# A change to a kernel

A Trainium2 kernel in raw Bass. Each change is traced through the code before it is run; then its result is given, and at the end why.

## The inputs

From the reference program:

~~~python
kernel_name = 'mk_sandwich_d1_jaxref_r4_0dc602'
_drawn_inputs = setup_inputs
def setup_inputs(seed: int=0):
    np.random.seed(seed)
    _w = jnp.asarray
    def _L0_attn_setup():
        import jax, jax.numpy as jnp
        import numpy as np
        D_MODEL = 256
        NUM_HEADS = 16
        D_K = D_MODEL // NUM_HEADS
        B, S = (4, 512)
        key = jax.random.key(seed)
        k1, k2, k3 = jax.random.split(key, 3)
        x = jax.random.normal(k1, (B, S, D_MODEL), dtype=jnp.float32)
        w_qkv = jax.random.normal(k2, (3, NUM_HEADS, D_K, D_MODEL), dtype=jnp.float32) / np.sqrt(D_MODEL)
        w_o = jax.random.normal(k3, (D_MODEL, D_MODEL), dtype=jnp.float32) / np.sqrt(D_MODEL)
        return {'x': x, 'w_qkv': w_qkv, 'w_o': w_o}
    _L0_attn_in = _L0_attn_setup()
    def _L0_ffn_setup():
        import jax, jax.numpy as jnp
        import numpy as np
        D_MODEL, D_FF, RANK = (256, 1024, 64)
        B, S = (4, 1024)
        key = jax.random.key(seed)
        ks = jax.random.split(key, 7)
        return {'x': jax.random.normal(ks[0], (B, S, D_MODEL), dtype=jnp.float32), 'U1': jax.random.normal(ks[1], (D_MODEL, RANK), dtype=jnp.float32) * 0.02, 'V1': jax.random.normal(ks[2], (RANK, D_FF), dtype=jnp.float32) * 0.02, 'b1': jnp.zeros((D_FF,), dtype=jnp.float32), 'U2': jax.random.normal(ks[3], (D_FF, RANK), dtype=jnp.float32) * 0.02, 'V2': jax.random.normal(ks[4], (RANK, D_MODEL), dtype=jnp.float32) * 0.02, 'b2': jnp.zeros((D_MODEL,), dtype=jnp.float32)}
    _L0_ffn_in = _L0_ffn_setup()
    _d = {'L0_attn_x': _L0_attn_in['x'], 'L0_attn_w_qkv': _L0_attn_in['w_qkv'], 'L0_attn_w_o': _L0_attn_in['w_o'], 'L0_ffn_U1': _L0_ffn_in['U1'], 'L0_ffn_V1': _L0_ffn_in['V1'], 'L0_ffn_b1': _L0_ffn_in['b1'], 'L0_ffn_U2': _L0_ffn_in['U2'], 'L0_ffn_V2': _L0_ffn_in['V2'], 'L0_ffn_b2': _L0_ffn_in['b2']}
    _x0 = _d['L0_attn_x']
    _d['L0_attn_x'] = jax.random.normal(jax.random.fold_in(jax.random.key(seed), 1), (8, 1024, 256), dtype=_x0.dtype)
    del _x0
    return _d
def setup_inputs(seed=0):
    import zlib
    import numpy as np
    out = dict(_drawn_inputs(seed))
    spreads = {'L0_ffn_b1': (0.0, 0.1), 'L0_ffn_b2': (0.0, 0.1)}
    factors = {'L0_ffn_U1': 3.59, 'L0_ffn_V1': 3.605}
    for name, (base, spread) in spreads.items():
        noise = np.random.default_rng([zlib.crc32(name.encode()), seed]).standard_normal(out[name].shape)
        drawn = base * np.exp(spread * noise) if base else spread * noise
        out[name] = jnp.asarray(drawn.astype(out[name].dtype))
    for name, factor in factors.items():
        out[name] = (out[name] * factor).astype(out[name].dtype)
    return out
~~~

## The kernel

This version passes the check below. Lines that stand in the diff are not repeated here, as marked.

~~~python
from contextlib import ExitStack
# ... lines 2 to 8 stand in the diff
P = 128
DK = 16
QUAD = 4
# ... lines 12 to 18 stand in the diff
    H = D // DK
    RANK = u1.shape[1]
    FF = v1.shape[1]
    NT = S // P
    NC = S // CH
    TC = CH // P
    KD = D // P
    NF = FF // P
    NQ = H // QUAD
    HT = P // DK
    VW = DK + 1
    STEPS = [(c, kt) for c in range(NC) for kt in range(TC * (c + 1))]
    NS = len(STEPS)
    TOTAL = NQ * NS
    def width(k):
        c, kt = STEPS[k]
        first = max(c * CH, kt * P)
        return first, (c + 1) * CH - first
    def diagonal(k):
        c, kt = STEPS[k]
        return kt >= TC * c
    def diagonals(s):
        return sum(diagonal(t % NS) for t in range(s))
    UNITS = [(i, j) for i in range(NT) for j in range(QUAD)]
    SPREAD = 9
    _cols = [width(k)[1] for k in range(SPREAD)]
    _all = sum(i + 1 for i, j in UNITS)
    UNITS_AT, _n, _done = [], 0, 0
    for k in range(SPREAD):
        goal = _all * sum(_cols[:k + 1]) / sum(_cols)
        here = []
        while _n < len(UNITS) and (_done < goal - 0.5 or k == SPREAD - 1):
            here.append(UNITS[_n])
            _done += UNITS[_n][0] + 1
            _n += 1
        UNITS_AT.append(here)
    UNITS_AT += [[] for _ in range(NS - SPREAD)]
    NU = len(UNITS)
    ctx = ExitStack()
    def sb(name, shape, dt=F32):
        return ctx.enter_context(nc.sbuf_tensor(name, shape, dt))
    sems = []
    def sem(name):
        s = ctx.enter_context(nc.semaphore(name))
        sems.append(s)
        return s
    with ctx:
        wqkv = sb("wqkv", [P, KD, 3 * D])
        wo = sb("wo", [P, KD, D])
        u1s = sb("u1s", [P, KD, RANK])
        v1s = sb("v1s", [RANK, FF])
        b1s = sb("b1s", [P, NF])
        u2s = sb("u2s", [P, NF, RANK])
        v2s = sb("v2s", [2 * RANK, D])
        b2s = sb("b2s", [P, D])
        ident = sb("ident", [P, P])
        mask = sb("mask", [P, S], BF16)
# ... lines 76 to 88 stand in the diff
        xres = sb("xres", [P, NT, D])
        y = sb("y", [P, NT, D])
        x2T = sb("x2T", [P, KD, CH])
        lowT = sb("lowT", [RANK, CH])
        hid = sb("hid", [P, NF, CH])
        attT = hid[:, :, :].rearrange("p f n -> p (f n)")[:, 0:KD * S].rearrange("p (k n) -> p k n", k=KD)
        backT = sb("backT", [2 * RANK, CH])
        bst = sb("bst", [P, 4, TC, 6])
        mv = sb("mv", [P, 4, TC, 2])
        rstd = sb("rstd", [P, 4, TC])
        ps_max = ctx.enter_context(nc.psum_tensor("ps_max", [P, 2, S], F32))
        ps_st = ctx.enter_context(nc.psum_tensor("ps_st", [P, 2, CH], F32))
        ps_pv = ctx.enter_context(nc.psum_tensor("ps_pv", [P, CH], F32))
        ps_side = ctx.enter_context(nc.psum_tensor("ps_side", [P, CH], F32))
        w_loaded = sem("w_loaded")
        consts_set = sem("consts_set")
        xin_loaded = [sem(f"xin_loaded{c}") for c in range(NC)]
        xres_loaded = sem("xres_loaded")
        max_full = sem("max_full")
        max_read = sem("max_read")
        st_full = sem("st_full")
        exp_done = sem("exp_done")
        masked = sem("masked")
        pv_done = sem("pv_done")
# ... lines 113 to 122 stand in the diff
        mrow_set = sem("mrow_set")
# ... lines 124 to 130 stand in the diff
            at = [[] for _ in range(TOTAL + 2)]
            at[0] += [("v", 0), ("v", 1)]
            at[3] += [("v", 2)]
            at[4] += [("v", 3)]
            for g in range(NQ):
                if g < NQ - 1 or nxt:
                    at[NS * g + SPREAD] += [("m", g)]
                at[NS * g + 6] += [("o", g, 0)]
                at[min(NS * (g + 1) + 1, TOTAL)] += [("o", g, 1)]
            if prev:
                at[1] += [("attT", 0, 0), ("attT", 0, 1)]
                at[2] += [("attT", 1, 0), ("attT", 1, 1)]
                for w in range(4):
                    at[4 + w] += [("wo", w)]
                slot = 12
                for c in range(NC):
                    for job in ffn(c):
                        at[slot] += [job]
                        slot += 1
            if nxt:
                for n, job in enumerate([("xT", c, kt) for c in range(NC) for kt in range(KD)]):
                    at[8 + n] += [job]
                for n, job in enumerate(way_in(0)):
                    at[12 + n] += [job]
                for n, job in enumerate(way_in(1)):
                    at[27 + 2 * n] += [job]
            return at
        def ffn(c):
            return ([("x2T", c, kt) for kt in range(KD)] + [("low", c)]
                    + [("hid", c, f) for f in range(NF)] + [("back", c), ("res", c, 0), ("res", c, 1)])
        def stats_at(prev, nxt):
            t = []
            if nxt:
                t += [(3, 0, 0), (5, 0, 1)]
            if prev:
                t += [(6, 1, 0), (8, 1, 1), (9, 2, 0), (10, 2, 1), (26, 3, 0), (40, 3, 1)]
            return sorted(t)
        def norms_at(prev, nxt):
            t = []
# ... lines 170 to 176 stand in the diff
        def block(b, prev, main, nxt, at, stats, norms, units_at):
            place = number(at)
            last = len(at)
            def m_jobs_before(n):
                return sum(1 for j in list(place)[:n] if j[0] == "m")
            def pe_program(pe):
                unit = 0
                def scores_for_max(g, i, j):
# ... lines 185 to 196 stand in the diff
                    g, k = divmod(s, NS)
                    c, kt = STEPS[k]
                    q0, n = width(k)
# ... lines 200 to 208 stand in the diff
                    q0, n = width(k)
                    pe.wait_ge(exp_done, QUAD * (s + 1))
                    if diagonal(k):
                        pe.wait_ge(masked, diagonals(s + 1))
                    if kt == 0 and NC * g + c >= 1:
                        pe.wait_ge(acc_read, NC * g + c)
                    if g == 0 and kt % 2 == 0:
                        pe.wait_ge(side_free, place[("v", kt // 2)] + 1)
                    for j in range(QUAD):
                        h = QUAD * g + j
                        mm = nc.tensor.matmul(ps_pv[32 * j:32 * j + 32, q0 - c * CH:q0 - c * CH + n],
                                              vaug[:, kt, h * VW:h * VW + 32], prob[:, s % RING, j, 0:n],
                                              start=(kt == 0), stop=(kt == TC * (c + 1) - 1))
                    mm.then_inc(pv_done, 1)
                def job(what, *a):
                    n = place[(what, *a)]
                    if n:
                        pe.wait_ge(side_free, n)
                    mm = None
                    if what in ("xT", "attT", "x2T"):
                        c, kt = a
                        if what == "attT":
# ... lines 231 to 237 stand in the diff
                    elif what == "qk":
                        tile, which, c = a
                        col = which * D + tile * P
                        for kt in range(KD):
                            mm = nc.tensor.matmul(ps_side[:, :], wqkv[:, kt, col:col + P],
                                                  xnT[:, kt, c * CH:(c + 1) * CH], start=(kt == 0), stop=(kt == KD - 1))
                    elif what in ("v", "wo"):
                        w, = a
                        src, wt, col = (xnT, wqkv, 2 * D) if what == "v" else (attT, wo, 0)
                        for t in range(2):
                            for kt in range(KD):
                                t0 = (2 * w + t) * P
                                mm = nc.tensor.matmul(ps_side[:, t * D:(t + 1) * D], src[:, kt, t0:t0 + P],
                                                      wt[:, kt, col:col + D], start=(kt == 0), stop=(kt == KD - 1))
                    elif what == "m":
                        pe.wait_ge(max_read, NU * (m_jobs_before(n) + 1))
                        mm = nc.tensor.transpose(ps_side[0:QUAD * NT, 0:P], rmax[:, :], ident[:, :])
                    elif what == "o":
                        g, c = a
                        pe.wait_ge(acc_read, NC * g + c + 1)
                        for t in range(TC):
                            mm = nc.tensor.transpose(ps_side[:, t * P:(t + 1) * P],
                                                     oacc[:, c, t * P:(t + 1) * P], ident[:, :])
                    elif what == "low":
                        c, = a
                        for kt in range(KD):
                            mm = nc.tensor.matmul(ps_side[0:RANK, :], u1s[:, kt, :], x2T[:, kt, :],
                                                  start=(kt == 0), stop=(kt == KD - 1))
                    elif what == "hid":
                        c, f = a
                        mm = nc.tensor.matmul(ps_side[:, :], v1s[:, f * P:(f + 1) * P], lowT[:, :], start=True, stop=True)
                    elif what == "back":
                        c, = a
                        pe.wait_ge(gelu_done, c + 1)
                        for f in range(NF):
                            r = RANK * (f % 2)
                            mm = nc.tensor.matmul(ps_side[r:r + RANK, :], u2s[:, f, :], hid[:, f, :],
                                                  start=(f < 2), stop=(f >= NF - 2))
                    elif what == "res":
                        c, w = a
                        for t in range(2):
                            t0 = (2 * w + t) * P
                            mm = nc.tensor.matmul(ps_side[:, t * D:(t + 1) * D], backT[:, t0:t0 + P], v2s[:, :],
                                                  start=True, stop=True)
                    mm.then_inc(side_full, 1)
                for s in range(last):
                    if main and s < TOTAL:
                        g, k = divmod(s, NS)
                        units = units_at[s]
                        g_next = (g + 1) % NQ
                        if k == 0 and units:
                            if g_next in (0, NQ - 1):
                                pe.wait_ge(stacked[g_next], 16 * STACK_DMAS)
                        if k == 0 and g >= 1:
                            pe.wait_ge(mrow_set, 16 * MROW_DMAS * g)
                        done = 0
                        for j in range(QUAD):
                            scores(s, j)
                            upto = len(units) * (j + 1) // QUAD
                            for i, jj in units[done:upto]:
                                scores_for_max(g_next, i, jj)
                            done = upto
                        if s >= 1:
                            times_v(s - 1)
                    elif main and s == TOTAL:
                        times_v(TOTAL - 1)
                    elif not main:
                        if units_at[s]:
                            pe.wait_ge(stacked[0], 16 * STACK_DMAS)
                        for i, jj in units_at[s]:
                            scores_for_max(0, i, jj)
                    for j in at[s]:
                        job(*j)
            def act_program(act):
                highs = 0
                def exponentials(s):
                    g, k = divmod(s, NS)
                    _, n = width(k)
                    if s >= RING:
                        act.wait_ge(pv_done, s - RING + 1)
                    for j in range(QUAD):
                        u = QUAD * s + j
                        act.wait_ge(st_full, u + 1)
                        nc.scalar.activation(prob[:, s % RING, j, 0:n], ps_st[:, u % 2, 0:n], ACT.Exp,
                                             scale=float(DK) ** -0.5).then_inc(exp_done, 1)
                def outputs(s):
                    g, k = divmod(s, NS)
                    c, kt = STEPS[k]
                    if kt != TC * (c + 1) - 1:
                        return
                    act.wait_ge(pv_done, s + 1)
                    if g:
                        act.wait_ge(side_full, place[("o", g - 1, c)] + 1)
                    nc.scalar.activation(oacc[:, c, :], ps_pv[:, :], ACT.Copy).then_inc(acc_read, 1)
                def job(what, *a):
                    nonlocal highs
                    n = place[(what, *a)]
                    if what in ("o", "res"):
                        return
                    act.wait_ge(side_full, n + 1)
                    if what in ("xT", "attT", "x2T"):
                        c, kt = a
                        dst = {"xT": xnT, "attT": attT, "x2T": x2T}[what]
                        c0 = 0 if what == "x2T" else c * CH
# ... lines 342 to 349 stand in the diff
                    elif what == "v":
                        w, = a
                        nc.scalar.activation(
                            vaug[:, 2 * w:2 * w + 2, 0:H * VW].rearrange("p t (h e) -> p t h e", e=VW)[:, :, :, 0:DK],
                            ps_side[:, :].rearrange("p (t h e) -> p t h e", t=2, e=DK), ACT.Copy).then_inc(side_free, 1)
                    elif what == "wo":
                        w, = a
                        nc.scalar.activation(y[:, 2 * w:2 * w + 2, :].rearrange("p t d -> p (t d)"), ps_side[:, :],
                                             ACT.Copy).then_inc(side_free, 1)
                    elif what == "m":
                        before = m_jobs_before(n)
                        if before:
                            act.wait_ge(mrow_set, 16 * MROW_DMAS * before)
                        nc.scalar.activation(mrow[:, 0, :], ps_side[0:QUAD * NT, 0:P], ACT.Copy,
                                             scale=-1.0).then_inc(high_done, 1)
                        highs += 1
                    elif what == "low":
                        nc.scalar.activation(lowT[:, :], ps_side[0:RANK, :], ACT.Copy).then_inc(side_free, 1)
                    elif what == "hid":
                        c, f = a
                        nc.scalar.activation(hid[:, f, :], ps_side[:, :], ACT.Identity,
                                             bias=b1s[:, f:f + 1]).then_inc(side_free, 1)
                        if f == NF - 1:
                            act.wait_ge(side_free, n + 1)
                            flat = hid[:, :, :].rearrange("p f n -> p (f n)")
                            nc.scalar.activation(flat, flat, ACT.Gelu_apprx_tanh).then_inc(gelu_done, 1)
                    elif what == "back":
                        nc.scalar.activation(backT[:, :], ps_side[:, :], ACT.Copy).then_inc(side_free, 1)
                for s in range(last):
                    if main and s < TOTAL:
                        exponentials(s)
                        if s >= 1:
                            outputs(s - 1)
                    elif main and s == TOTAL:
                        outputs(TOTAL - 1)
                    for j in at[s]:
                        job(*j)
            def dve_program(dve):
# ... lines 388 to 393 stand in the diff
                    ins.then_inc(dve_step, 1)
                    return steps
                def maxima(i, j):
                    nonlocal unit
                    dve.wait_ge(max_full, unit + 1)
                    keys = (i + 1) * P
                    nc.vector.tensor_tensor_reduce(
                        out=ps_max[:, unit % 2, 0:keys], in0=ps_max[:, unit % 2, 0:keys], in1=mask[:, S - keys:S], scale=1.0,
                        scalar=NEG, op0=ALU.add, op1=ALU.max,
                        accum_out=rmax[:, j * NT + i:j * NT + i + 1]).then_inc(max_read, 1)
                    unit += 1
                def statistics(n, c):
                    if n == 0:
                        dve.wait_ge(xin_loaded[c], 16)
                        src = xin
                    elif n == 1:
# ... lines 410 to 422 stand in the diff
                    for t in range(TC):
                        ins = nc.vector.bn_aggr(mv[:, n, t, :], bst[:, n, t, :])
# ... lines 425 to 446 stand in the diff
                        tiles = ps_side[:, :].rearrange("p (t j e) -> p t j e", t=TC, e=32)
                        at_ = step(nc.vector.reciprocal(rden[:, :, :], tiles[:, :, :, DK]))
                        dve.wait_ge(dve_step, at_)
                        nc.vector.tensor_tensor(
                            att[:, TC * c:TC * (c + 1), g * QUAD * DK:(g + 1) * QUAD * DK]
                            .rearrange("p t (j e) -> p t j e", e=DK),
                            tiles[:, :, :, 0:DK], rden[:, :, :].unsqueeze(3).to_broadcast([P, TC, QUAD, DK]),
                            ALU.mult).then_inc(side_free, 1)
                    elif what == "res":
                        c, w = a
                        dve.wait_ge(side_full, n + 1)
                        t0 = TC * c + 2 * w
                        nc.vector.tensor_tensor(y[:, t0:t0 + 2, :], ps_side[:, :].rearrange("p (t d) -> p t d", t=2),
                                                b2s[:, :].unsqueeze(1).to_broadcast([P, 2, D]),
                                                ALU.add).then_inc(side_free, 1)
                for s in range(last):
                    if s < len(units_at):
                        for i, j in units_at[s]:
# ... lines 465 to 470 stand in the diff
            def pool_program(pool):
                steps = 0
                def step(ins):
                    nonlocal steps
                    steps += 1
                    ins.then_inc(pool_step, 1)
                    return steps
                def mask_diagonal(s):
                    pool.wait_ge(exp_done, QUAD * (s + 1))
# ... lines 480 to 535 stand in the diff
                      .then_inc(xres_loaded, 16)
                if nxt:
                    bn = b + 1
                    for c in range(NC):
                        sl = slice(TC * c, TC * (c + 1))
                        src = x_b[bn] if isinstance(bn, int) else x_b[bass.ds(bn, 1)][0]
# ... lines 542 to 565 stand in the diff
                if main:
                    sp.wait_ge(stacked[NQ - 1], 16 * STACK_DMAS)
                if nxt:
                    for g in range(NQ - 1):
                        sp.wait_ge(stacked[g], 16 * STACK_DMAS)
                if ms:
                    sp.wait_ge(mrow_set, 16 * MROW_DMAS * ms)
                if prev:
                    sp.wait_ge(stored, 16 * NC)
            for s_ in sems:
                nc.sync.sem_clear(s_)
            nc.all_engine_barrier()
            with nc.Block() as blk:
                blk.tensor(pe_program)
                blk.scalar(act_program)
# ... lines 581 to 587 stand in the diff
                loads = [(wqkv, w_qkv_t.rearrange("(k p) m -> p k m", p=P)), (wo, w_o_t.rearrange("(k p) m -> p k m", p=P)),
                         (u1s, u1.rearrange("(k p) r -> p k r", p=P)), (v1s, v1), (b1s, b1_t),
                         (u2s, u2.rearrange("(f p) r -> p f r", p=P)),
                         (v2s[0:RANK, :], v2), (v2s[RANK:2 * RANK, :], v2),
                         (b2s, b2.partition_broadcast(P)), (ident, ident_in)]
                for dst, src in loads:
                    sp.dma_start(dst[:], src).then_inc(w_loaded, 16)
                sp.wait_ge(w_loaded, 16 * len(loads))
# ... lines 596 to 604 stand in the diff
            def _(pool):
                nc.gpsimd.memset(mask[:, :], 0.0).then_inc(consts_set, 1)
                pool.wait_ge(consts_set, 1)
# ... lines 608 to 616 stand in the diff
                g, k = divmod(s, NS)
                units_at.append(UNITS_AT[k] if g < NQ - 1 or nxt else [])
            block(b, prev, True, nxt, schedule(prev, nxt), stats_at(prev, nxt), norms_at(prev, nxt), units_at)
        full(0, False, True)
        with nc.Fori(1, B - 1) as b:
# ... lines 622 to 631 stand in the diff
    from concourse.bass_utils import run_bass_kernel_spmd
    x = np.ascontiguousarray(L0_attn_x)
    d = x.shape[-1]
    arrays = {
        "x": x,
        "w_qkv_t": np.ascontiguousarray(np.asarray(L0_attn_w_qkv).reshape(3 * d, d).T),
        "w_o_t": np.ascontiguousarray(np.asarray(L0_attn_w_o).T),
        "u1": np.ascontiguousarray(L0_ffn_U1),
        "v1": np.ascontiguousarray(L0_ffn_V1),
        "b1_t": np.ascontiguousarray(np.asarray(L0_ffn_b1).reshape(-1, P).T),
        "u2": np.ascontiguousarray(L0_ffn_U2),
        "v2": np.ascontiguousarray(L0_ffn_V2),
        "b2": np.ascontiguousarray(L0_ffn_b2),
        "ident_in": np.eye(P, dtype=np.float32),
    }
    nc = bacc.Bacc("TRN2", target_bir_lowering=False, num_devices=1)
    args = [nc.dram_tensor(n + "_dram", list(a.shape), mybir.dt.from_np(a.dtype), kind="ExternalInput").ap()
            for n, a in arrays.items()]
    out = nc.dram_tensor("out_dram", list(x.shape), F32, kind="ExternalOutput").ap()
    build(nc, *args, out)
    return run_bass_kernel_spmd(nc, [{n + "_dram": a for n, a in arrays.items()}], core_ids=[0]).results[0]["out_dram"]
~~~

## The check

Each version is built for the chip and then run in the instruction-level simulator with its race detector on. The run must end, and the outputs must be finite and agree with the reference within bounds. A version can fail by a data race, a semaphore race, a deadlock, NaN or inf, wrong values, a read of memory that it has not written, or a refusal by the build. The simulator fills memory that was never written with NaN and refuses most reads of bytes that still belong to an earlier tile.

## Change 1, to the kernel above

~~~diff
--- before.py
+++ after.py
@@ -2,7 +2,6 @@
 import concourse.bass as bass
 from concourse import mybir
 F32 = mybir.dt.float32
-F32R = mybir.dt.float32r
 BF16 = mybir.dt.bfloat16
 ALU = mybir.AluOpType
 ACT = mybir.ActivationFunctionType
@@ -12,7 +11,9 @@
 CH = 512
 EPS = 1e-5
 NEG = -3.0e38
-STACK = 3 * DK
+Q_PARTS = ((0, 3), (0, 2), (0, 1))
+K_PARTS = ((0, 3), (1, 2), (2, 1))
+STACK = 6 * DK
 RING = 3
 def build(nc, x, w_qkv_t, w_o_t, u1, v1, b1_t, u2, v2, b2, ident_in, out):
     B, S, D = x.shape
@@ -76,13 +77,14 @@
         mhalf = sb("mhalf", [P, NT])
         xin = sb("xin", [P, NT, D])
         xnT = sb("xnT", [P, KD, S])
-        parts = sb("parts", [P, 2, 2, S], F32R)
-        qst = sb("qst", [P, NQ, 2, S], F32R)
-        kst = sb("kst", [P, NQ, 2, S], F32R)
+        parts = sb("parts", [P, 2, 3, S], BF16)
+        rest = sb("rest", [P, 2, CH])
+        qst = sb("qst", [P, NQ, QUAD, S], BF16)
+        kst = sb("kst", [P, NQ, QUAD, S], BF16)
         vaug = sb("vaug", [P, NT, H * VW + DK])
         prob = sb("prob", [P, RING, QUAD, CH])
         rmax = sb("rmax", [P, QUAD * NT])
-        mrow = sb("mrow", [QUAD * NT, 2, P], F32R)
+        mrow = sb("mrow", [QUAD * NT, 2, P], BF16)
         oacc = sb("oacc", [P, 2, CH])
         rden = sb("rden", [P, TC, QUAD])
         att = sb("att", [P, NT, D])
@@ -113,10 +115,14 @@
         acc_read = sem("acc_read")
         side_full = sem("side_full")
         side_free = sem("side_free")
+        split_done = sem("split_done")
+        spilled = [sem(f"spilled{n}") for n in range(4)]
         high_done = sem("high_done")
         gelu_done = sem("gelu_done")
         stats_done = [sem(f"stats_done{n}") for n in range(4)]
+        root_done = [sem(f"root_done{n}") for n in range(4)]
         norm_done = [sem(f"norm_done{n}") for n in range(4)]
+        added = {n: sem(f"added{n}") for n in (1, 3)}
         dve_step = sem("dve_step")
         pool_step = sem("pool_step")
         stacked = [sem(f"stacked{g}") for g in range(NQ)]
@@ -124,7 +130,8 @@
         stored = sem("stored")
         x_b = x.rearrange("b (t p) d -> b p t d", p=P)
         out_b = out.rearrange("b (t p) d -> b p t d", p=P)
-        STACK_DMAS = QUAD * 6
+        scratch = nc.dram_tensor("parts_scratch", [2, 2, P, 3, S], BF16, kind="Internal").ap()
+        STACK_DMAS = 12
         def way_in(tile, later=()):
             return [("qk", tile, which, c) for which in range(2) for c in range(NC)]
         def schedule(prev, nxt):
@@ -170,7 +177,7 @@
             if nxt:
                 t += [(4, 0, 0), (6, 0, 1)]
             if prev:
-                t += [(7, 1, 0), (8, 1, 1), (10, 2, 0), (11, 2, 1), (27, 3, 0), (41, 3, 1)]
+                t += [(7, 1, 0), (9, 1, 1), (10, 2, 0), (11, 2, 1), (27, 3, 0), (41, 3, 1)]
             return sorted(t)
         def number(at):
             return {job: n for n, job in enumerate(j for jobs in at for j in jobs)}
@@ -185,12 +192,11 @@
                     nonlocal unit
                     if unit >= 2:
                         pe.wait_ge(max_read, unit - 1)
-                    r, p = 64 * (j % 2), j // 2
                     keys = (i + 1) * P
                     for k0 in range(0, keys, CH):
                         k1 = min(k0 + CH, keys)
-                        mm = nc.tensor.matmul(ps_max[:, unit % 2, k0:k1], qst[r:r + STACK, g, p, i * P:(i + 1) * P],
-                                              kst[r:r + STACK, g, p, k0:k1], start=True, stop=True)
+                        mm = nc.tensor.matmul(ps_max[:, unit % 2, k0:k1], qst[0:STACK, g, j, i * P:(i + 1) * P],
+                                              kst[0:STACK, g, j, k0:k1], start=True, stop=True)
                     mm.then_inc(max_full, 1)
                     unit += 1
                 def scores(s, j):
@@ -200,9 +206,8 @@
                     u = QUAD * s + j
                     if u >= 2:
                         pe.wait_ge(exp_done, u - 1)
-                    r, p = 64 * (j % 2), j // 2
-                    nc.tensor.matmul(ps_st[:, u % 2, 0:n], kst[r:r + STACK + 2, g, p, kt * P:(kt + 1) * P],
-                                     qst[r:r + STACK + 2, g, p, q0:q0 + n], start=True, stop=True).then_inc(st_full, 1)
+                    nc.tensor.matmul(ps_st[:, u % 2, 0:n], kst[:, g, j, kt * P:(kt + 1) * P],
+                                     qst[:, g, j, q0:q0 + n], start=True, stop=True).then_inc(st_full, 1)
                 def times_v(s):
                     g, k = divmod(s, NS)
                     c, kt = STEPS[k]
@@ -231,7 +236,7 @@
                             src, t0 = att, TC * c
                         else:
                             src, t0 = (xin if what == "xT" else y), TC * c
-                            pe.wait_ge(norm_done[0 if what == "xT" else 2], c + 1)
+                            pe.wait_ge(norm_done[0 if what == "xT" else 2], TC * (c + 1))
                         for t in range(TC):
                             mm = nc.tensor.transpose(ps_side[:, t * P:(t + 1) * P],
                                                      src[:, t0 + t, kt * P:(kt + 1) * P], ident[:, :])
@@ -342,8 +347,8 @@
                         nc.scalar.activation(dst[:, kt, c0:c0 + CH], ps_side[:, :], ACT.Copy).then_inc(side_free, 1)
                     elif what == "qk":
                         tile, which, c = a
-                        if (which, c) == (0, 0) and (tile or main):
-                            act.wait_ge(stacked[1 if tile else NQ - 1], 16 * STACK_DMAS)
+                        if tile:
+                            act.wait_ge(spilled[which], 16)
                         nc.scalar.activation(parts[:, which, 0, c * CH:(c + 1) * CH], ps_side[:, :],
                                              ACT.Copy).then_inc(high_done, 1)
                         highs += 1
@@ -388,6 +393,7 @@
                 unit = 0
                 steps = 0
                 highs = 0
+                rests = 0
                 def step(ins):
                     nonlocal steps
                     steps += 1
@@ -410,13 +416,13 @@
                         dve.wait_ge(side_free, place[("wo", 2 * c + 1)] + 1)
                         src = y
                     elif n == 2:
-                        dve.wait_ge(norm_done[1], c + 1)
+                        dve.wait_ge(added[1], TC * (c + 1))
                         src = xres
                     else:
                         dve.wait_ge(side_free, place[("res", c, 1)] + 1)
                         src = y
                     if c:
-                        dve.wait_ge(norm_done[n], c)
+                        dve.wait_ge(norm_done[n], TC * c)
                     for t in range(TC):
                         at_ = step(nc.vector.bn_stats(bst[:, n, t, :], src[:, TC * c + t, :]))
                     dve.wait_ge(dve_step, at_)
@@ -425,22 +431,33 @@
                         if t < TC - 1:
                             step(ins)
                     ins.then_inc(stats_done[n], 1)
+                def normalise(n, c):
+                    dve.wait_ge(root_done[n], c + 1)
+                    src = {0: xin, 1: y, 2: xres, 3: y}[n]
+                    dst = xin if n == 0 else y
+                    for t in range(TC):
+                        tt = TC * c + t
+                        nc.vector.tensor_scalar(dst[:, tt, :], src[:, tt, :], mv[:, n, t, 0:1],
+                                                rstd[:, n, t:t + 1], ALU.subtract, ALU.mult).then_inc(norm_done[n], 1)
                 def job(what, *a):
-                    nonlocal highs
+                    nonlocal highs, rests
                     n = place[(what, *a)]
                     if what == "qk":
                         tile, which, c = a
                         highs += 1
                         dve.wait_ge(high_done, highs)
-                        nc.vector.tensor_tensor(parts[:, which, 1, c * CH:(c + 1) * CH], ps_side[:, :],
-                                                parts[:, which, 0, c * CH:(c + 1) * CH].bitcast(F32),
+                        rests += 1
+                        if rests > 2:
+                            dve.wait_ge(split_done, rests - 2)
+                        nc.vector.tensor_tensor(rest[:, (rests - 1) % 2, :], ps_side[:, :],
+                                                parts[:, which, 0, c * CH:(c + 1) * CH],
                                                 ALU.subtract).then_inc(side_free, 1)
                     elif what == "m":
                         highs += 1
                         dve.wait_ge(high_done, highs)
                         nc.vector.scalar_tensor_tensor(
                             out=mrow[:, 1, :], in0=ps_side[0:QUAD * NT, 0:P], scalar=-1.0,
-                            in1=mrow[:, 0, :].bitcast(F32), op0=ALU.mult, op1=ALU.subtract).then_inc(side_free, 1)
+                            in1=mrow[:, 0, :], op0=ALU.mult, op1=ALU.subtract).then_inc(side_free, 1)
                     elif what == "o":
                         g, c = a
                         dve.wait_ge(side_full, n + 1)
@@ -465,6 +482,9 @@
                             maxima(i, j)
                     for j in at[s]:
                         job(*j)
+                    for when, n, c in norms:
+                        if when == s:
+                            normalise(n, c)
                     for when, n, c in stats:
                         if when == s:
                             statistics(n, c)
@@ -480,56 +500,66 @@
                     tile = prob[:, s % RING, :, 0:P]
                     nc.gpsimd.affine_select(out=tile, in_=tile, compare_op=ALU.is_ge, fill=0.0, base=0,
                                             pattern=[[0, QUAD], [1, P]], channel_multiplier=-1).then_inc(masked, 1)
-                def normalise(n, c):
+                def inverse_root(n, c):
                     pool.wait_ge(stats_done[n], c + 1)
-                    var = mv[:, n, :, 1]
-                    k = step(nc.gpsimd.tensor_scalar(rstd[:, n, :], var, EPS, None, ALU.add))
+                    k = step(nc.gpsimd.tensor_scalar(rstd[:, n, :], mv[:, n, :, 1], EPS, None, ALU.add))
                     pool.wait_ge(pool_step, k)
-                    k = step(nc.gpsimd.tensor_tensor(out=rstd[:, n, :], in0=rstd[:, n, :], in1=mhalf[:, 0:TC], op=ALU.pow))
-                    pool.wait_ge(pool_step, k)
+                    nc.gpsimd.tensor_tensor(out=rstd[:, n, :], in0=rstd[:, n, :], in1=mhalf[:, 0:TC],
+                                            op=ALU.pow).then_inc(root_done[n], 1)
+                def add_residual(n, c):
                     if n == 1 and c == 0:
                         pool.wait_ge(xres_loaded, 16)
-                    if n == 3:
-                        pass
-                    for t in range(TC):
-                        tt = TC * c + t
-                        src = {0: xin, 1: y, 2: xres, 3: y}[n]
-                        dst = {0: xin, 1: y, 2: y, 3: y}[n]
-                        ins = nc.gpsimd.tensor_scalar(dst[:, tt, :], src[:, tt, :], mv[:, n, t, 0:1],
-                                                      rstd[:, n, t:t + 1], ALU.subtract, ALU.mult)
-                        if n in (0, 2):
-                            if t < TC - 1:
-                                step(ins)
-                        else:
-                            k = step(ins)
-                    if n in (1, 3):
-                        pool.wait_ge(pool_step, k)
-                        dst = xres if n == 1 else y
-                        sl = slice(TC * c, TC * (c + 1))
-                        ins = nc.gpsimd.tensor_tensor(out=dst[:, sl, :], in0=y[:, sl, :], in1=xres[:, sl, :], op=ALU.add)
-                    ins.then_inc(norm_done[n], 1)
+                    dst = xres if n == 1 else y
+                    for t in range(TC * c, TC * (c + 1)):
+                        pool.wait_ge(norm_done[n], t + 1)
+                        nc.gpsimd.tensor_tensor(out=dst[:, t, :], in0=y[:, t, :], in1=xres[:, t, :],
+                                                op=ALU.add).then_inc(added[n], 1)
+                splits = 0
+                def split(which, c, n):
+                    nonlocal splits
+                    pool.wait_ge(side_free, n + 1)
+                    src = rest[:, splits % 2, :]
+                    sl = slice(c * CH, (c + 1) * CH)
+                    k = step(nc.gpsimd.tensor_copy(parts[:, which, 1, sl], src))
+                    pool.wait_ge(pool_step, k)
+                    nc.gpsimd.tensor_tensor(out=parts[:, which, 2, sl], in0=src, in1=parts[:, which, 1, sl],
+                                            op=ALU.subtract).then_inc(split_done, 1)
+                    splits += 1
                 for s in range(last):
                     if main and s < TOTAL and diagonal(s % NS):
                         mask_diagonal(s)
+                    for j in at[s]:
+                        if j[0] == "qk":
+                            split(j[2], j[3], place[j])
+                    for when, n, c in stats:
+                        if when == s:
+                            inverse_root(n, c)
                     for when, n, c in norms:
-                        if when == s:
-                            normalise(n, c)
-            def stack(sp, g):
-                for j in range(QUAD):
-                    src0 = (QUAD * (g % 2) + j) * DK
-                    r, p = 64 * (j % 2), j // 2
-                    for dst, which, order in ((qst, 0, (0, 1, 0)), (kst, 1, (0, 0, 1))):
-                        for n, part in enumerate(order):
-                            sp.dma_start(dst[r + n * DK:r + (n + 1) * DK, g, p, :].bitcast(F32),
-                                         parts[src0:src0 + DK, which, part, :].bitcast(F32)).then_inc(stacked[g], 16)
-            def max_rows(sp, g, count):
+                        if when == s and n in (1, 3):
+                            add_residual(n, c)
+            def spill(sp, tile):
+                for which in range(2):
+                    n = place[("qk", tile, which, NC - 1)]
+                    sp.wait_ge(side_free, n + 1)
+                    sp.wait_ge(split_done, sum(1 for j in list(place)[:n + 1] if j[0] == "qk"))
+                    sp.dma_start(scratch[tile, which], parts[:, which, :, :]).then_inc(spilled[2 * tile + which], 16)
+            def stack(sp, g, waits=True):
+                tile, h0 = g // 2, QUAD * (g % 2)
+                for dst, which, runs in ((qst, 0, Q_PARTS), (kst, 1, K_PARTS)):
+                    if waits:
+                        sp.wait_ge(spilled[2 * tile + which], 16)
+                    row = 0
+                    for first, count in runs:
+                        rows = scratch[tile, which, h0 * DK:(h0 + QUAD) * DK].rearrange("(j p) a n -> a p j n", p=DK)
+                        for n in range(count):
+                            part = first + n if which == 0 else K_PARTS.index((first, count))
+                            sp.dma_start(dst[row:row + DK, g, :, :], rows[part]).then_inc(stacked[g], 16)
+                            row += DK
+            def max_rows(sp, g):
                 sp.wait_ge(side_free, place[("m", g)] + 1)
-                gn = (g + 1) % NQ
-                for j in range(QUAD):
-                    r, p = 64 * (j % 2) + STACK, j // 2
-                    for part in range(2):
-                        sp.dma_start(qst[r + part:r + part + 1, gn, p, :].bitcast(F32).rearrange("a (i q) -> a i q", q=P),
-                                     mrow[NT * j:NT * (j + 1), part, :].bitcast(F32)).then_inc(mrow_set, 16)
+                for part in range(2):
+                    row = qst[STACK + part:STACK + part + 1, (g + 1) % NQ, :, :]
+                    sp.dma_start(row.rearrange("a j (i q) -> a (j i) q", q=P), mrow[:, part, :]).then_inc(mrow_set, 16)
             def sp_program(sp):
                 if prev:
                     sp.dma_start(xres[:, :, :], x_b[bass.ds(b - 1, 1)][0] if not isinstance(b, int) else x_b[b - 1])\
@@ -542,24 +572,32 @@
                         sp.dma_start(xin[:, sl, :], src[:, sl, :]).then_inc(xin_loaded[c], 16)
                 ms = 0
                 if main:
-                    stack(sp, NQ - 1)
+                    stack(sp, NQ - 1, waits=False)
                     for g in range(NQ):
+                        if nxt and g == 1:
+                            spill(sp, 0)
+                            stack(sp, 0)
                         if g < NQ - 1 or nxt:
-                            max_rows(sp, g, ms)
+                            max_rows(sp, g)
                             ms += 1
-                        if nxt and g < NQ - 1:
-                            sp.wait_ge(side_free, place[("qk", g // 2, 1, NC - 1)] + 1)
+                        if nxt and g == 1:
                             sp.wait_ge(st_full, QUAD * NS * (g + 1))
-                            stack(sp, g)
+                            stack(sp, 1)
+                        if nxt and g == 2:
+                            spill(sp, 1)
+                            sp.wait_ge(st_full, QUAD * NS * (g + 1))
+                            stack(sp, 2)
                 elif nxt:
-                    for g in range(NQ - 1):
-                        sp.wait_ge(side_free, place[("qk", g // 2, 1, NC - 1)] + 1)
-                        stack(sp, g)
-                    max_rows(sp, NQ - 1, ms)
+                    for tile in range(2):
+                        spill(sp, tile)
+                        stack(sp, 2 * tile)
+                        if tile == 0:
+                            stack(sp, 1)
+                    max_rows(sp, NQ - 1)
                     ms += 1
                 if prev:
                     for c in range(NC):
-                        sp.wait_ge(norm_done[3], c + 1)
+                        sp.wait_ge(added[3], TC * (c + 1))
                         sl = slice(TC * c, TC * (c + 1))
                         dst = out_b[b - 1] if isinstance(b, int) else out_b[bass.ds(b - 1, 1)][0]
                         sp.dma_start(dst[:, sl, :], y[:, sl, :]).then_inc(stored, 16)
@@ -581,7 +619,7 @@
                 blk.vector(dve_program)
                 blk.gpsimd(pool_program)
                 blk.sync(sp_program)
-        MROW_DMAS = 2 * QUAD
+        MROW_DMAS = 2
         with nc.Block() as blk:
             @blk.sync
             def _(sp):
@@ -596,9 +634,10 @@
             @blk.vector
             def _(dve):
                 nc.vector.memset(mhalf[:, :], -0.5)
-                for r in (32, 96):
-                    nc.vector.memset(kst[r:r + 32, :, :, :].bitcast(F32), 1.0)
-                    nc.vector.memset(qst[r:r + 32, :, :, :].bitcast(F32), 0.0)
+                nc.vector.memset(qst[STACK:P, :, :, :], 0.0)
+                nc.vector.memset(kst[STACK:P, :, :, :], 0.0).then_inc(dve_step, 1)
+                dve.wait_ge(dve_step, 1)
+                nc.vector.memset(kst[STACK:STACK + 2, :, :, :], 1.0)
                 nc.vector.memset(vaug[:, :, H * VW:], 0.0)
                 nc.vector.memset(vaug[:, :, 0:H * VW].rearrange("p t (h e) -> p t h e", e=VW)[:, :, :, DK], 1.0)
             @blk.gpsimd
@@ -608,9 +647,9 @@
                 tri = mask[:, S - P:S]
                 nc.gpsimd.affine_select(out=tri, in_=tri, compare_op=ALU.is_ge, fill=NEG, base=0,
                                         pattern=[[-1, P]], channel_multiplier=1)
-        at = [[("xT", c, kt) for c in range(NC) for kt in range(KD)], way_in(0), way_in(1), [], [("m", NQ - 1)]]
-        units = [[], [], [], UNITS, []]
-        block(-1, False, False, True, at, [(0, 0, 0), (0, 0, 1)], [(0, 0, 0), (0, 0, 1)], units)
+        at = [[], [], [("xT", c, kt) for c in range(NC) for kt in range(KD)], way_in(0), way_in(1), [], [("m", NQ - 1)]]
+        units = [[], [], [], [], [], UNITS, []]
+        block(-1, False, False, True, at, [(0, 0, 0), (0, 0, 1)], [(1, 0, 0), (1, 0, 1)], units)
         def full(b, prev, nxt):
             units_at = []
             for s in range(TOTAL):
@@ -622,10 +661,10 @@
             full(b, True, True)
         full(B - 1, True, False)
         at = [[("attT", c, kt) for c in range(NC) for kt in range(KD)] + [("wo", w) for w in range(4)]]
-        at += [ffn(0), [], ffn(1), []]
+        at += [[], [], [], ffn(0), [], ffn(1), []]
         block(B, True, False, False, at,
-              [(0, 1, 0), (0, 1, 1), (0, 2, 0), (0, 2, 1), (2, 3, 0), (4, 3, 1)],
-              [(0, 1, 0), (0, 1, 1), (0, 2, 0), (0, 2, 1), (2, 3, 0), (4, 3, 1)], [[] for _ in at])
+              [(0, 1, 0), (0, 1, 1), (2, 2, 0), (2, 2, 1), (4, 3, 0), (6, 3, 1)],
+              [(1, 1, 0), (1, 1, 1), (3, 2, 0), (3, 2, 1), (5, 3, 0), (7, 3, 1)], [[] for _ in at])
 def kernel(L0_attn_x, L0_attn_w_qkv, L0_attn_w_o, L0_ffn_U1, L0_ffn_V1, L0_ffn_b1, L0_ffn_U2, L0_ffn_V2, L0_ffn_b2):
     import numpy as np
     from concourse import bacc
~~~

### Trace

1. The diff, hunk by hunk.
- Constants: F32R goes, `Q_PARTS`/`K_PARTS` come, `STACK` is 96.
- SBUF: `parts`, `qst`, `kst`, `mrow` become bf16 and `rest` is new.
- Semaphores: `split_done`, `spilled[4]`, `root_done[4]`, `added{1,3}`.
- DRAM `scratch`; `STACK_DMAS = 12`; one entry of `norms_at` moves from 8 to 9.
- PE: `scores_for_max` reads rows 0:96, `scores` reads all 128 rows, and the `norm_done` target of "xT"/"x2T" becomes `TC * (c + 1)`.
- ACT: "qk" waits on `spilled[which]` for tile 1 only.
- DVE: `statistics` waits on `added[1]` and on `norm_done[n]` with `TC * c`; `normalise` moves here; "qk" writes `rest`.
- Pool: `inverse_root`, `add_residual`, `split`.
- SP: `spill`, a new `stack`, a new `max_rows`, a new order of calls, and the store waits on `added[3]`.
- Set-up: `MROW_DMAS = 2`, memsets of rows 96 to 127, new `at` and norms lists for the first and last blocks, and a new stats list for the last.

2. Space. Before, `parts` took 2·2·1024·4 = 16384 bytes per partition. Now it takes 2·3·1024·2 = 12288, and `rest` adds 2·512·4 = 4096. `qst` and `kst` stay at 4·4·1024·2 = 32768 each, and `mrow` shrinks by 512. There is no growth. The eleven new semaphores are few beside the 256 on the core, of which some are reserved.

3. Do the split products pair correctly? For q, `part = first + n` gives 0,1,2,0,1,0. For k, `K_PARTS.index((first, count))` gives 0,0,0,1,1,2. The pairs are q0k0, q1k0, q2k0, q0k1, q1k1, q0k2: every product of order two or less, once each. This makes 12 DMAs per group, equal to `STACK_DMAS`. `rows[part]` is [16, 4, 1024] and so is `dst[row:row + DK, g, :, :]`. Closed.

4. Rows 96 to 127. Both stacks are zeroed there, and `kst` rows 96 and 97 become 1.0 after `dve.wait_ge(dve_step, 1)`. `max_rows` fills `qst` rows 96 and 97: `mrow` has 32 partitions in the order j·8 + i, which matches `"a j (i q) -> a (j i) q"`. Each call issues two DMAs, so PE's wait is 32·g. Every one of the 128 rows is written before `scores` reads it.

5. Does `spill(sp, 1)` overwrite `scratch[1]` while `stack(sp, NQ - 1, waits=False)` reads it? NS is 12, and `way_in(1)` sits at slots 27, 29, 31 and 33. At step 24, `g_next` is 3 and PE waits `stacked[3]` for 192 before any of those jobs. The spill of each half waits for the `side_free` of that half's last job, so it follows. Closed by `pe.wait_ge(stacked[g_next], 16 * STACK_DMAS)`.

6. Does `stack(sp, 0)` in a main block overwrite `qst[:, 0]` too early? It follows the spill, which waits for the "qk" job at slot 15. PE reads group 0 for scores in steps 0 to 11, and the Trainium skill's TensorE page says MATMULs complete in program order. Closed. For groups 1 and 2 the `st_full` waits of 96 and 144 remain.

7. `rest` has two slots. DVE's third write waits `split_done` ≥ 1. Pool reads after `side_free` ≥ n + 1 and increments `split_done` on the op that reads the slot last. ACT's tile-1 write of `parts` follows `spilled[which]`. Closed.

8. The residual and norm chain in a full block, for n = 0: statistics for c = 0 at slot 3, normalise at 4, statistics for c = 1 at 5, normalise at 6. Within a step, DVE runs units, jobs, norms, then stats. The wait at slot 5 is `dve.wait_ge(norm_done[n], TC * c)` = 4, and the four increments come from DVE's own normalise at slot 4. It can be met. For n = 1, statistics at 6 and 8 with norms at 7 and 9: also met. For n = 2, statistics at 9 and 10, with norms at 10 and 11. At step 10, norms precede stats, so it is met too.

9. The first block has lists of its own: stats `[(0, 0, 0), (0, 0, 1)]` and norms `[(1, 0, 0), (1, 0, 1)]`. By hand on DVE:
- s = 0, units and jobs: empty. Norms: none has `when == 0`.
- s = 0, `statistics(0, 0)`: waits `xin_loaded[0]` ≥ 16, skips `if c:`, runs four `bn_stats` and four `bn_aggr`, and increments `stats_done[0]` to 1.
- s = 0, `statistics(0, 1)`: waits `xin_loaded[1]` ≥ 16, then, as c is 1, waits `norm_done[0]` ≥ 4.

10. Who can raise `norm_done[0]` to 4? The old Pool `normalise`, which ended in `ins.then_inc(norm_done[n], 1)`, is removed. The only incrementer in the new code is DVE's `normalise(n, c)`, with `.then_inc(norm_done[n], 1)` per tile. In this block it is called at s = 1, behind the waiting instruction on the same in-order queue. `norm_done[0]` was cleared by `nc.sync.sem_clear(s_)` at the block's start, so it stays 0.

11. Can another engine help? Pool does `inverse_root(0, 0)` at s = 0 and sets `root_done[0]` to 1, then waits `stats_done[0]` ≥ 2, which DVE never reaches. PE has nothing at s = 0 and 1; at s = 2 its first "xT" job waits `norm_done[0]` ≥ 4. ACT waits `side_full`. SP, in `spill(sp, 0)`, waits `side_free`. All five stand still. In the passing code Pool raised the semaphore while DVE waited, so the same two stats entries at slot 0 were harmless; moving `normalise` to DVE turns the wait into a wait on itself.

12. The last block repeats the shape: stats `(0, 1, 0), (0, 1, 1)` with norms at 1, and `(2, 2, 0), (2, 2, 1)` with norms at 3. Both would stop the same way, but the first block is met earlier.

13. Anything sooner? The bf16 operands are legal for ACT output, DVE input beside a PSUM fp32 input, Pool in SBUF, and PE. Each narrow write goes to SBUF, not PSUM. The set-up memsets start at partition 96 and the two that overlap are ordered by `dve_step`. No race or refusal appears in the printed lines before the stall.

14. Weighing. The arithmetic, the scratch traffic and the main-block order all close. The self-wait in `statistics(0, 1)` of the first block depends on no timing and holds on every schedule. The forecast is a deadlock in the first block, with DVE at `norm_done[0]` ≥ 4.

Verdict before the run: it deadlocks (chance of passing: 3 in 100).

### Result

The version deadlocked.

~~~text
DeadlockException: Deadlock detected!
simulate(): machine quiescent with 45 timeline(s) still parked — deadlock:
  core 0 I-151: parked on SemWait { wait: SyncWait { sync_type: semaphore, id: 129, ant_name: Some("norm_done0"), wait_mode: sem_ge_imm, wait_value: Some(4), wait_reg: None }, receive_overhead_ns: 29 }
  core 0 I-282: parked on SemWait { wait: SyncWait { sync_type: semaphore, id: 112, ant_name: Some("side_full"), wait_mode: sem_ge_imm, wait_value: Some(1), wait_reg: None }, receive_overhead_ns: 8 }
[cut]
~~~

## Trying a fix

Steps 9 and 10 found this fault: in the first block, `statistics(0, 1)` waits for `norm_done0` at 4 ahead of DVE's own `normalise(0, 0)`. Timeline I-151 is parked on that semaphore at that value, for which PE's first "xT" job waits too. PE's missing first "xT" transpose likely explains I-282 at `side_full` 1; the message is cut. Step 12's last block needs the same reordering.

~~~diff
--- before.py
+++ after.py
@@ -650,5 +650,5 @@
         at = [[], [], [("xT", c, kt) for c in range(NC) for kt in range(KD)], way_in(0), way_in(1), [], [("m", NQ - 1)]]
         units = [[], [], [], [], [], UNITS, []]
-        block(-1, False, False, True, at, [(0, 0, 0), (0, 0, 1)], [(1, 0, 0), (1, 0, 1)], units)
+        block(-1, False, False, True, at, [(0, 0, 0), (1, 0, 1)], [(1, 0, 0), (2, 0, 1)], units)
         def full(b, prev, nxt):
             units_at = []
@@ -664,6 +664,6 @@
         at += [[], [], [], ffn(0), [], ffn(1), []]
         block(B, True, False, False, at,
-              [(0, 1, 0), (0, 1, 1), (2, 2, 0), (2, 2, 1), (4, 3, 0), (6, 3, 1)],
-              [(1, 1, 0), (1, 1, 1), (3, 2, 0), (3, 2, 1), (5, 3, 0), (7, 3, 1)], [[] for _ in at])
+              [(0, 1, 0), (1, 1, 1), (2, 2, 0), (3, 2, 1), (4, 3, 0), (6, 3, 1)],
+              [(1, 1, 0), (2, 1, 1), (3, 2, 0), (4, 2, 1), (5, 3, 0), (7, 3, 1)], [[] for _ in at])
 def kernel(L0_attn_x, L0_attn_w_qkv, L0_attn_w_o, L0_ffn_U1, L0_ffn_V1, L0_ffn_b1, L0_ffn_U2, L0_ffn_V2, L0_ffn_b2):
     import numpy as np
~~~

Norms precede statistics within a DVE step, so each first half is normalised before the second half's statistics reuse `mv`. In the last block, Pool adds residual (1, 0) at step 1 and (1, 1) at step 2, ahead of the `added[1]` waits at 4 and 8. "x2T" for c = 1 starts at step 6, after its normalise at 4. No space or count changes. A second fault in the long main block, or in bf16 precision, remains the chief risk. Chance of passing: 82 in 100.

The patched version passed the check.

The pass confirms that both reordered lists run to the end with right values and no race; the patched version was not run on a chip. The patch cures the fault and keeps the move of `normalise` to DVE. It gives up having both halves' statistics in one step, so for n = 0, 1 and 2 the second half's statistics and norms come a step later in those two lists. The entries for n = 3 do not change. No run tested the last block's hunk alone.

## Why change 1 failed

The deciding rule comes from the code: one engine's stream cannot pass its own wait to reach the only increment that meets it. In the earlier kernel Pool ran `normalise` at s = 0, on another stream, so the same two statistics entries could share that step. A chip would hang too, since each engine has its own instruction stream and this one waits on itself (not run).

The trace in hindsight. Steps 9 to 11 decided it, and they hold: the wait stands ahead of the only increments that can meet it, and no other engine can help. The two pairs of step 12 in the last block, for n = 1 and for n = 2, were real by the code but not reached. The patched version's pass also supports, in the simulator, the closings of steps 3 to 8, whose lines the repair leaves alone. The trace did not say what the wait guards, namely `bst`, `mv` and `rstd`, which c = 0 and c = 1 share; the repair keeps that wait and puts the increments ahead of it.

To carry over. When work that increments a semaphore moves to the engine that waits on it, run that engine's stream by hand for every block's schedule, the short first and last ones included, and check that each increment which the wait counts and this engine now issues comes before the wait. If the wait is to be dropped instead, check first that the buffers it guards are no longer reused, or that something else orders their reuse.
